# A change to a kernel

A Trainium2 kernel in raw Bass. Each change is traced through the code before it is run; then its result is given, and at the end why.

## The inputs

The reference program's inputs, by name, type and shape:

~~~text
x: float32 [4, 512, 128]
ctx_1024: float32 [4, 32, 128]
mask_BxS2_bk0: bool [4, 32]
mask_BxSxS2_if1: int32 [4, 512, 32]
g_xattn: float32 [4]
g_ffn: float32 [4]
L0_xattn_Wq: float32 [128, 128]
L0_xattn_bq: float32 [128]
L0_xattn_Wk: float32 [128, 128]
L0_xattn_bk: float32 [128]
L0_xattn_Wv: float32 [128, 128]
L0_xattn_bv: float32 [128]
L0_xattn_Wo: float32 [128, 128]
L0_xattn_bo: float32 [128]
L0_ffn_weight: float32 [128, 128]
L0_ffn_bias: float32 [128]
L0_ffn_delta_w: float32 [128, 4]
L0_ffn_delta_act: float32 [1]
L1_xattn_Wq: float32 [128, 128]
L1_xattn_bq: float32 [128]
L1_xattn_Wk: float32 [128, 128]
L1_xattn_bk: float32 [128]
L1_xattn_Wv: float32 [128, 128]
L1_xattn_bv: float32 [128]
L1_xattn_Wo: float32 [128, 128]
L1_xattn_bo: float32 [128]
L1_ffn_Wr: float32 [128, 8]
L1_ffn_br: float32 [8]
L1_ffn_W1: float32 [8, 128, 512]
L1_ffn_b1: float32 [8, 512]
L1_ffn_g1: float32 [8, 512]
L1_ffn_be1: float32 [8, 512]
L1_ffn_W2: float32 [8, 512, 128]
L1_ffn_b2: float32 [8, 128]
L1_ffn_g2: float32 [8, 128]
L1_ffn_be2: float32 [8, 128]
L2_xattn_ln1_g: float32 [128]
L2_xattn_ln1_b: float32 [128]
L2_xattn_ln2_g: float32 [128]
L2_xattn_ln2_b: float32 [128]
L2_xattn_Wq: float32 [128, 1024]
L2_xattn_Wkv: float32 [128, 2048]
L2_xattn_Wo: float32 [1024, 128]
L2_ffn_w_ln1: float32 [128]
L2_ffn_Wq: float32 [128, 1024]
L2_ffn_Wkva: float32 [128, 48]
L2_ffn_Wkvb: float32 [16, 512]
L2_ffn_Wo: float32 [1024, 128]
L2_ffn_w_ln2: float32 [128]
L2_ffn_Wgate: float32 [128, 8]
L2_ffn_expert_bias: float32 [8]
L2_ffn_Wg: float32 [8, 128, 64]
L2_ffn_Wu: float32 [8, 128, 64]
L2_ffn_Wd: float32 [8, 64, 128]
L2_ffn_sWg: float32 [1, 128, 64]
L2_ffn_sWu: float32 [1, 128, 64]
L2_ffn_sWd: float32 [1, 64, 128]
L3_xattn_rms_scale: float32 [128]
L3_xattn_q_w: float32 [4, 128, 32]
L3_xattn_kv_w: float32 [2, 1, 128, 32]
L3_xattn_out_w: float32 [4, 32, 128]
L3_ffn_gate_w: float32 [64, 128]
L3_ffn_gate_bias: float32 [64]
L3_ffn_eg_w: float32 [64, 64, 128]
L3_ffn_eu_w: float32 [64, 64, 128]
L3_ffn_ed_w: float32 [64, 128, 64]
L3_ffn_sg_w: float32 [128, 128]
L3_ffn_su_w: float32 [128, 128]
L3_ffn_sd_w: float32 [128, 128]
~~~

## The kernel

This version passes the check below. Parts that the changes do not touch are left out, as marked.

~~~python
import concourse.bass as bass
from concourse import mybir
from collections import namedtuple
from contextlib import ExitStack
import numpy as np
FP32 = mybir.dt.float32
BF16 = mybir.dt.bfloat16
I32 = mybir.dt.int32
ALU = mybir.AluOpType
ACT = mybir.ActivationFunctionType
AX = mybir.AxisListType
P = 128
B, S, D = 4, 512, 128
T = S // P
K = 32
NK2 = S + K
E8 = 8
F1 = 512
FC = F1 // P
H1, HD1 = 16, 8
H2, HD2 = 16, 64
PAIRS = H2 * HD2 // P
LAT, ROPE, NOPE = 16, 32, 32
H3, HD3 = 4, 32
E3, I3, GRP = 64, 64, 8
CH3 = E3 * I3 // 512
SH3 = 128
LN_EPS = 1e-5
BIG = 3.0e38
# ... lines 30 to 32 left out
FP4_MAX = 6.0
ROUND_MAGIC = 1.5 * 2.0 ** 22
# ... lines 35 to 41 stand in the diff
            for n in names:
                if n not in sem_sets[parity]:
# ... lines 44 to 50 left out
        def sb(name, shape, dt=FP32):
            return ctx.enter_context(nc.sbuf_tensor(name, shape, dt))
# ... lines 53 to 55 left out
        def chained(eng, sem, start=0):
            count = [start]
            def link(instruction):
                count[0] += 1
# ... lines 60 to 75 stand in the diff
            if len(shape) == 3:
                v = v.rearrange("p (a b) -> p a b", a=shape[1])
# ... lines 78 to 178 stand in the diff
        mka = sb("mka", [P, 2, 64])
        mkb = sb("mkb", [P, 2, 64])
        mvo = sb("mvo", [P, 4, D])
        scale3 = sb("scale3", [P, 1])
        wq3b = sb("wq3b", [P, H3, HD3])
        wk3a = sb("wk3a", [P, H3, HD3])
# ... lines 185 to 191 stand in the diff
        cap3 = sb("cap3", [P, K])
# ... lines 193 to 199 stand in the diff
        kt0 = sb("kt0", [P, K])
        vt0 = sb("vt0", [P, K])
# ... lines 202 to 212 left out
        mv = sb("mv", [P, T, 2])
        rstd = sb("rstd", [P, T])
        rtmp = sb("rtmp", [P, T])
# ... lines 216 to 222 stand in the diff
        red = sb("red", [P, T * H1])
        red2 = sb("red2", [P, T * H1])
        qtt = part(region_b, 0, [P, PAIRS, S])
        ktt = part(region_a, 5 * H2 * HD2, [P, PAIRS, NK2])
# ... lines 227 to 232 stand in the diff
        psum_of = sb("psum_of", [P, T * H2])
        rinv = sb("rinv", [P, T * H2])
        latv = sb("latv", [P, T, 2 * LAT])
# ... lines 236 to 250 left out
        ysb = sb("ysb", [P, 2, T, D])
# ... lines 252 to 256 left out
        def fp4_quantise(link, xb, groups, exp2_d, work, amax, scale):
            n = xb.shape[1]
            wide = [P, n, 32]
# ... lines 260 to 273 left out
        b1_parts = part(region_c, 2048, [E8, 3, F1 // 2]).bitcast(BF16)
        w2_gained = nc.dram_tensor("w2_gained", (P, E8 * FC, D), FP32, kind="Internal").ap()
        s = sems(0, "zeroed", "loaded", "act", "dve", "pool", "pe", "rows", "wq_ready", "w2_scaled")
# ... lines 277 to 289 stand in the diff
                sp.wait_ge(s.w2_scaled, 1)
                sp.dma_start(w2_gained, w2).then_inc(s.w2_scaled, 16)
                sp.wait_ge(s.w2_scaled, 17)
            @block.scalar
            def _(act):
                act.wait_ge(s.loaded, 16 * n_loads)
# ... lines 296 to 315 left out
            def _(pe):
                pe.wait_ge(s.loaded, 16 * n_loads)
# ... lines 318 to 326 left out
                for e in range(E8):
                    for c in range(FC):
                        mm = nc.tensor.matmul(bank(4 + e // 4)[:, 128 * (e % 4):128 * (e % 4) + 128],
                                              be1[:, FC * e + c:FC * e + c + 1].broadcast_to([P, P]),
                                              w2[:, FC * e + c, :], start=(c == 0), stop=(c == FC - 1))
                mm.then_inc(s.pe, 1)
                pe.wait_ge(s.wq_ready, 1)
# ... lines 334 to 340 stand in the diff
                nc.gpsimd.tensor_scalar(bq1s[:, :], bq1[:, :], float(HD1) ** -0.5, None, ALU.mult)
                nc.gpsimd.tensor_scalar(wq0s[:, :], bq0[:, :], float(D) ** -0.5, None, ALU.mult)
                nc.gpsimd.tensor_scalar(wgate2[:, :], wgate2[:, :], wl2[:, 0:1], None, ALU.mult)
# ... lines 344 to 353 left out
                nc.gpsimd.tensor_copy(b1_parts[:, 2, :], resid).then_inc(s.rows, 1)
            @block.vector
            def _(dve):
# ... lines 357 to 364 left out
                dve.wait_ge(s.loaded, 16 * n_loads)
# ... lines 366 to 368 left out
                nc.vector.tensor_scalar(scale3[:, :], rs3[:, :], 1.0, None, ALU.add).then_inc(s.wq_ready, 1)
# ... lines 370 to 386 left out
                for h in range(H3):
# ... lines 388 to 390 left out
                    nc.vector.tensor_scalar(wv3[:, h, :], wkv3[:, 1, :], scale3[:, 0:1], None, ALU.mult)
                dve.wait_ge(s.pe, 3)
                nc.vector.tensor_tensor(bias2[:, :], psum[:, 4 * 512:6 * 512], b2, ALU.add)
# ... lines 394 to 404 stand in the diff
                nc.vector.bn_stats(stats[:, t, :], src[:, t, :]).then_inc(s.stat, 1)
            for t in range(T):
                dve.wait_ge(s.stat, t + 1)
                nc.vector.bn_aggr(mv[:, t, :], stats[:, t, :]).then_inc(s.mv, 1)
# ... lines 409 to 425 stand in the diff
                nc.vector.tensor_scalar(dst[:, t, :], x[:, t, :], mv[:, t, 0:1], scale[:, t:t + 1],
                                        ALU.subtract, ALU.mult).then_inc(sem, 1)
        def transpose_tokens(pe, s, src, dst):
            for t in range(T):
                pe.wait_ge(s.xn, t + 1)
                mm = nc.tensor.transpose(dst[:, P * t:P * (t + 1)], src[:, t, :], ident[:, :])
            mm.then_inc(s.xt, 1)
        def softmax_vector(dve, link, s, psum_view, cap, g, j=0, stage=None):
# ... lines 434 to 448 left out
        def top2_vector(dve, link, s, logits, bias):
            l8, e8, c8 = lg[:, :, 0:8], lge[:, :, 0:8], comb[:, :, 0:8]
            wide = [P, T, 8]
# ... lines 452 to 455 left out
            nc.vector.tensor_tensor(e8, l8, m8[:, :, 0:1].broadcast_to(wide), ALU.subtract).then_inc(s.gshift, 1)
# ... lines 457 to 462 left out
        c0 = sems(1, "loaded", "proj", "kv", "blk", "vo", "cstat", "cn", "ct", "cact", "cdve", "cpool", "cap", "capchain", "kvx")
# ... lines 464 to 473 left out
        def context_block(b):
            s = c0
            with nc.Block() as block:
# ... lines 477 to 512 left out
                def _(act):
                    for j, (dst, bias) in enumerate(((kt0, bk0), (vt0, bv0), (kt1, bk1), (vt1, bv1))):
                        act.wait_ge(s.proj, 4)
                        nc.scalar.activation(dst[:, :], bank(0)[:, K * j:K * j + K], ACT.Identity,
                                             bias=bias[:, 0:1]).then_inc(s.kv, 1)
# ... lines 518 to 528 left out
                def _(pool):
# ... lines 530 to 542 left out
                    for dst, src in ((kblk3, kt3[:, 0, :]), (vblk3, vt3[:, :])):
                        nc.gpsimd.tensor_tensor(dst[:, :, :], over(src, 1, [P, H3, K]),
                                                over(hmask3[:, :], 2, [P, H3, K]), ALU.mult).then_inc(s.blk, 1)
                @block.vector
                def _(dve):
                    link = chained(dve, s.cdve)
                    dve.wait_ge(s.loaded, 80)
                    nc.vector.bn_stats(stats[0:K, 0, :], ctx_tok[:, :]).then_inc(s.cstat, 1)
                    dve.wait_ge(s.cstat, 1)
                    nc.vector.bn_aggr(mv[0:K, 0, :], stats[0:K, 0, :]).then_inc(s.cstat, 1)
# ... lines 553 to 562 left out
                    nc.vector.tensor_scalar(ctx_n[:, 0, :], ctx_tok[:, :], hr[0:K, 1, 0:1], None, ALU.mult).then_inc(s.cn, 1)
# ... lines 564 to 570 left out
                    nc.vector.tensor_tensor(kt3[:, 0, :], kt3[:, 0, :], kt3[:, 1, :], ALU.add).then_inc(s.kvx, 1)
        def small_attention(s, layer, rstd_eps, heads, scale):
# ... lines 573 to 575 left out
            with nc.Block() as block:
                @block.sync
                def _(sp):
# ... lines 579 to 585 stand in the diff
                    norm_rstd(pool, s, rstd_eps)
                @block.vector
                def _(dve):
# ... lines 589 to 591 left out
                    if layer == 3:
                        dve.wait_ge(s.q, 2)
                        nc.vector.tensor_tensor(qt[:, :], bank(1), cosq3[:, :], ALU.mult).then_inc(s.cosm, 1)
                        nc.vector.tensor_tensor(pt[:, 0, :], bank(2), sinq3[:, :], ALU.mult).then_inc(s.cosm, 1)
                        dve.wait_ge(s.cosm, 2)
                        nc.vector.tensor_tensor(qt[:, :], qt[:, :], pt[:, 0, :], ALU.add).then_inc(s.qt, 1)
# ... lines 598 to 605 left out
                def _(act):
                    act.wait_ge(s.xt, 1)
                    nc.scalar.activation(xnt[:, :], bank(0), ACT.Copy).then_inc(s.xnt, 1)
                    if layer == 0:
                        act.wait_ge(s.q, 1)
                        nc.scalar.activation(qt[:, :], bank(1), ACT.Identity, bias=wq0s[:, 0:1],
                                             scale=scale).then_inc(s.qt, 1)
                    softmax_exp(act, s, g)
                    act.wait_ge(s.pt, 1)
                    nc.scalar.activation(pt[0:width, 0, :], bank(4)[0:width, :], ACT.Copy).then_inc(s.pts, 1)
                @block.tensor
                def _(pe):
                    transpose_tokens(pe, s, xn, bank(0))
                    pe.wait_ge(s.xnt, 1)
                    if layer == 0:
                        nc.tensor.matmul(bank(1), wq0[:, :], xnt[:, :], start=True, stop=True).then_inc(s.q, 1)
# ... lines 622 to 679 left out
        def attention_1():
            s = a1
            with nc.Block() as block:
# ... lines 683 to 723 left out
                def _(pe):
# ... lines 725 to 736 left out
                    for t in range(T):
# ... lines 738 to 743 left out
                        mm.then_inc(s.pt, 1)
# ... lines 745 to 751 left out
        def moe_1():
            s = f1
            n_items = E8 * T
            with nc.Block() as block:
# ... lines 756 to 760 left out
                def _(pool):
# ... lines 762 to 765 left out
                    def hidden(i):
                        pool.wait_ge(s.hmv, i + 1)
                        link(nc.gpsimd.tensor_scalar(hr[:, i % 2, 0:1], hmv[:, i % 2, 1:2], LN_EPS, None, ALU.add))
                        if i >= 2:
# ... lines 770 to 790 stand in the diff
                    nc.scalar.activation(xnt[:, :], bank(0), ACT.Copy).then_inc(s.xnt, 1)
# ... lines 792 to 794 left out
                    nc.scalar.activation(gate_t, bank(7)[0:E8, :], ACT.Copy).then_inc(s.gts, 1)
# ... lines 796 to 805 left out
                    def relu_rows(e):
                        act.wait_ge(s.yb, e + 1)
# ... lines 808 to 820 stand in the diff
                    norm_stats(dve, s, x)
                    norm_apply(dve, s, 2, rstd, xn, s.xn)
# ... lines 823 to 826 left out
                    def hidden(i):
                        dve.wait_ge(s.relu, i + 1)
                        nc.vector.bn_stats(hstat[:, i % 2, :], hsb[:, i % 2, :]).then_inc(s.hstat, 1)
                        dve.wait_ge(s.hstat, i + 1)
                        nc.vector.bn_aggr(hmv[:, i % 2, :], hstat[:, i % 2, :]).then_inc(s.hmv, 1)
# ... lines 832 to 837 left out
                    def rows_bias(e):
                        dve.wait_ge(s.y, T * (e + 1))
                        if e >= 2:
                            dve.wait_ge(s.acc, e - 1)
                        nc.vector.tensor_tensor(ysb[:, e % 2, :, :], bank(5 + e % 2).rearrange("p (t d) -> p t d", t=T),
                                                over(bias2[:, D * e:D * e + D], 1, [P, T, D]), ALU.add).then_inc(s.yb, 1)
                    def rows_stats(e):
                        dve.wait_ge(s.yrelu, e + 1)
                        for t in range(T):
                            nc.vector.bn_stats(stats[:, t, :], yr[:, e % 2, t, :]).then_inc(s.ystat, 1)
                        if e >= 1:
                            dve.wait_ge(s.yrstd, e)
                        for t in range(T):
                            dve.wait_ge(s.ystat, T * e + t + 1)
                            nc.vector.bn_aggr(mv[:, t, :], stats[:, t, :]).then_inc(s.ymv, 1)
                    def rows_norm(e):
                        dve.wait_ge(s.yrstd, e + 1)
# ... lines 855 to 872 stand in the diff
                @block.tensor
                def _(pe):
# ... lines 875 to 890 left out
                    def hidden(i):
                        e, t = i // T, i % T
                        if i >= 2:
                            pe.wait_ge(s.relu, i - 1)
                        nc.tensor.matmul(bank(1 + i % 2), xnt[:, P * t:P * (t + 1)], w1[:, e, :],
                                         start=True, stop=False)
                        nc.tensor.matmul(bank(1 + i % 2), pick[:, e, :], b1_rows[:, :],
                                         start=False, stop=True).then_inc(s.h, 1)
# ... lines 899 to 926 left out
        def attend(s, spec):
            n_items = H2 * T
# ... lines 929 to 939 left out
            def gpsimd(pool):
                for h in range(H2):
# ... lines 942 to 946 left out
                    lo = 64 * (h % 2)
                    nc.gpsimd.tensor_copy(qpad[lo:lo + 64, h % 2, :], qtt[lo:lo + 64, h // 2, :]).then_inc(s.qp, 1)
            def tensor(pe):
# ... lines 950 to 976 left out
                def values(i):
# ... lines 978 to 985 left out
                    lo = spec.vw * (h % per)
# ... lines 987 to 1004 left out
            def vector(dve):
# ... lines 1006 to 1009 left out
                def normalise(i):
# ... lines 1011 to 1013 left out
                    row = psb[:, i % 3, 0:keys(i)]
# ... lines 1015 to 1060 left out
        def attention_2():
# ... lines 1062 to 1075 left out
            with nc.Block() as block:
                @block.sync
                def _(sp):
                    clear_set(sp, 1)
                @block.gpsimd
# ... lines 1081 to 1087 stand in the diff
                def _(pe):
                    transpose_tokens(pe, s, xn, bank(7))
# ... lines 1090 to 1100 left out
                    for n in range(10):
                        k, half = n // 2, n % 2
                        rows = P if k < 4 else K
# ... lines 1104 to 1108 left out
                    pe.wait_ge(s.ev_act, PAIRS)
                    pe.wait_ge(s.ev_dve, PAIRS + 1)
# ... lines 1111 to 1113 left out
                def _(act):
                    act.wait_ge(s.xt, 1)
                    nc.scalar.activation(kvt[:, 0:S], bank(7), ACT.Identity, bias=lb2[:, 0:1],
                                         scale=lg2[:, 0:1]).then_inc(s.xnt, 1)
                    for c in range(PAIRS):
                        act.wait_ge(s.pq, 2 + 2 * c)
                        nc.scalar.activation(qtt[:, c, :], bank((2 * c) % 4), ACT.Copy,
                                             scale=float(HD2) ** -0.5).then_inc(s.ev_act, 1)
                    for n in range(10):
                        k, half = n // 2, n % 2
                        rows = P if k < 4 else K
                        act.wait_ge(s.pq, 2 + 2 * PAIRS + n)
# ... lines 1126 to 1128 left out
                                             ACT.Copy).then_inc(s.vq, 1)
                    heads.scalar(act)
# ... lines 1131 to 1137 stand in the diff
                        dve.wait_ge(s.pq, 3 + 2 * c)
                        nc.vector.tensor_copy(ktt[:, c, 0:S], bank((2 * c + 1) % 4)).then_inc(s.ev_dve, 1)
# ... lines 1140 to 1143 left out
        def attention_2f():
# ... lines 1145 to 1153 left out
            with nc.Block() as block:
                @block.sync
                def _(sp):
                    clear_set(sp, 0)
# ... lines 1158 to 1163 stand in the diff
                        dst = ktt[:, 0, 0:S] if n == 0 else qtt[:, n - 1, :]
                        nc.gpsimd.tensor_tensor(dst, dst, pt[:, n % 2, :], ALU.add).then_inc(s.rot, 1)
                    pool.wait_ge(s.rot, PAIRS + 1)
                    heads.gpsimd(pool)
                @block.tensor
                def _(pe):
# ... lines 1170 to 1185 left out
                    pe.wait_ge(s.rot, PAIRS + 1)
# ... lines 1187 to 1193 left out
                                         ACT.Copy).then_inc(s.latv, 1)
                    heads.scalar(act)
# ... lines 1196 to 1202 stand in the diff
                        if n >= 2:
                            dve.wait_ge(s.rot, n - 1)
# ... lines 1205 to 1210 stand in the diff
                    dve.wait_ge(s.y, 1)
                    dve.wait_ge(s.y1, T)
                    nc.vector.tensor_tensor(y1[:, :, :], xn[:, :, :], bank(0).rearrange("p (t d) -> p t d", t=T),
                                            ALU.add).then_inc(s.y1, 1)
# ... lines 1215 to 1217 left out
        def swiglu_items(s, items, layer):
            n_items = len(items)
# ... lines 1220 to 1257 left out
            def scalar(act):
# ... lines 1259 to 1264 left out
                def copy(i):
                    it = items[i]
                    rows = min(P, it.w)
# ... lines 1268 to 1306 left out
        def moe_2():
            s = e2
            items = []
# ... lines 1310 to 1315 left out
            work = swiglu_items(s, items, 2)
# ... lines 1317 to 1360 left out
        def moe_3(b):
            s = e3
            items = []
# ... lines 1364 to 1371 left out
            work = swiglu_items(s, items, 3)
# ... lines 1373 to 1449 left out
def kernel(**inputs):
# ... lines 1451 to 1457 left out
    cos2 = np.concatenate([np.cos(ang), np.ones((32, S))], axis=0)
    sin2 = np.concatenate([np.sin(ang), np.zeros((32, S))], axis=0)
    timescale = 10000.0 ** (2.0 / HD3 * np.arange(HD3 // 2))
# ... lines 1461 to 1508 stand in the diff
        arr = np.ascontiguousarray(arr)
# ... lines 1510 to 1515 stand in the diff
~~~

## The check

Each version is built for the chip and then run in the instruction-level simulator with its race detector on. The run must end, and the outputs must be finite and agree with the reference within bounds. A version can fail by a data race, a semaphore race, a deadlock, NaN or inf, wrong values, a read of memory that it has not written, or a refusal by the build. The simulator fills memory that was never written with NaN and refuses most reads of bytes that still belong to an earlier tile.

## Change 1, to the kernel above

~~~diff
--- before.py
+++ after.py
@@ -35,7 +35,7 @@
 LN2 = float(np.log(2.0))
 def record(**fields):
     return namedtuple("Record", fields)(**fields)
-def flamingo_kernel(nc, a, out):
+def flamingo_kernel(nc, a, at, early_at, out):
     with ExitStack() as ctx:
         sem_sets = ({}, {})
         def sems(parity, *names):
@@ -60,16 +60,6 @@
                 instruction.then_inc(sem, 1)
                 eng.wait_ge(sem, count[0])
             return link
-        loads = []
-        def resident(name, shape, src, dt=FP32):
-            t = sb("w_" + name, shape, dt)
-            loads.append((t[:], src))
-            return t
-        def column(name, key):
-            return resident(name, [P, 1], a[key].rearrange("(p o) -> p o", o=1))
-        def row_on_all(name, key, n, pattern=None):
-            src = a[key] if pattern is None else a[key].rearrange(pattern)
-            return resident(name, [P, n], src.partition_broadcast(P))
         def part(region, offset, shape):
             n = int(np.prod(shape[1:]))
             v = region[0:shape[0], offset:offset + n]
@@ -78,101 +68,57 @@
             if len(shape) == 4:
                 v = v.rearrange("p (a b c) -> p a b c", a=shape[1], b=shape[2])
             return v
-        def early(region, offset, name, shape, src):
-            v = part(region, offset, shape)
-            loads.append((v, src))
-            return v
+        weights = sb("weights", [P, a["weights"].shape[1]])
+        def resident(name, *shape):
+            offset, rows = at[name]
+            return part(weights, offset, [rows, *shape])
         region_a = sb("region_a", [P, 5 * H2 * HD2 + PAIRS * NK2])
         region_b = sb("region_b", [P, PAIRS * S])
         region_c = sb("region_c", [P, T * H2 * HD2])
-        ident = resident("ident", [P, P], a["c_ident"])
-        causal = resident("causal", [P, P], a["c_causal"])
-        cos2 = resident("cos2", [P, S], a["c_cos2"])
-        sin2 = resident("sin2", [P, S], a["c_sin2"])
-        cosq3 = resident("cosq3", [P, S], a["c_cosq3"])
-        sinq3 = resident("sinq3", [P, S], a["c_sinq3"])
-        cosk3 = resident("cosk3", [P, K], a["c_cosk3"])
-        sink3 = resident("sink3", [P, K], a["c_sink3"])
-        hmask1 = resident("hmask1", [P, H1], a["c_hmask1"])
-        hmask3 = resident("hmask3", [P, H3], a["c_hmask3"])
-        gates = resident("gates", [P, 2, 4], a["gates"].partition_broadcast(P))
-        wq0 = resident("wq0", [P, P], a["L0_xattn_Wq"])
-        wk0 = resident("wk0", [P, P], a["L0_xattn_Wk"])
-        wv0 = resident("wv0", [P, P], a["L0_xattn_Wv"])
-        wo0 = resident("wo0", [P, P], a["L0_xattn_Wo"])
-        bq0 = column("bq0", "L0_xattn_bq")
-        bk0 = column("bk0", "L0_xattn_bk")
-        bv0 = column("bv0", "L0_xattn_bv")
-        bo0 = row_on_all("bo0", "L0_xattn_bo", D)
-        fw0 = resident("fw0", [P, T, 32], a["L0_ffn_weight"].rearrange("o (g k) -> o g k", k=32))
-        fb0 = row_on_all("fb0", "L0_ffn_bias", D)
-        dw0 = resident("dw0", [P, 4], a["L0_ffn_delta_w"])
-        da0 = row_on_all("da0", "L0_ffn_delta_act", 1)
-        wq1 = resident("wq1", [P, P], a["L1_xattn_WqT"])
-        wk1 = resident("wk1", [P, P], a["L1_xattn_WkT"])
-        wv1 = resident("wv1", [P, P], a["L1_xattn_WvT"])
-        wo1 = resident("wo1", [P, P], a["L1_xattn_WoT"])
-        bq1 = column("bq1", "L1_xattn_bq")
-        bk1 = column("bk1", "L1_xattn_bk")
-        bv1 = column("bv1", "L1_xattn_bv")
-        bo1 = row_on_all("bo1", "L1_xattn_bo", D)
-        wr1 = resident("wr1", [P, E8], a["L1_ffn_Wr"])
-        br1 = row_on_all("br1", "L1_ffn_br", E8)
+        def early(name, *shape):
+            offset, rows = early_at[name]
+            return part(region_b, offset, [rows, *shape])
+        ident, causal = resident("ident", P), resident("causal", P)
+        cos2, sin2 = resident("cos2", S), resident("sin2", S)
+        cosq3, sinq3 = resident("cosq3", S), resident("sinq3", S)
+        cosk3, sink3 = resident("cosk3", K), resident("sink3", K)
+        hmask1, hmask3 = resident("hmask1", H1), resident("hmask3", H3)
+        gates = resident("gates", 2, 4)
+        wq0, wk0, wv0, wo0 = (resident(n, P) for n in ("wq0", "wk0", "wv0", "wo0"))
+        bq0, bk0, bv0, bo0 = resident("bq0", 1), resident("bk0", 1), resident("bv0", 1), resident("bo0", D)
+        fw0, fb0, dw0, da0 = resident("fw0", 4, 32), resident("fb0", D), resident("dw0", 4), resident("da0", 1)
+        wq1, wk1, wv1, wo1 = (resident(n, P) for n in ("wq1", "wk1", "wv1", "wo1"))
+        bq1, bk1, bv1, bo1 = resident("bq1", 1), resident("bk1", 1), resident("bv1", 1), resident("bo1", D)
+        wr1, br1 = resident("wr1", E8), resident("br1", E8)
+        g1, be1 = resident("g1", E8 * FC), resident("be1", E8 * FC)
+        g2, be2 = resident("g2", E8 * D), resident("be2", D)
+        lg1, lb1, lg2, lb2 = (resident(n, 1) for n in ("lg1", "lb1", "lg2", "lb2"))
+        wq2, wkv2, wo2 = resident("wq2", H2 * HD2), resident("wkv2", 2 * H2 * HD2), resident("wo2", PAIRS, D)
+        wl1, wl2 = resident("wl1", 1), resident("wl2", 1)
+        mkva = resident("mkva", LAT + ROPE)
+        mkvb = resident("mkvb", 4, 4, 2 * LAT)
+        wgate2, bgate2 = resident("wgate2", E8), resident("bgate2", E8)
+        wg2, wu2, wd2 = resident("wg2", E8, 64), resident("wu2", E8, 64), resident("wd2", 4, D)
+        sgu2, sd2 = resident("sgu2", 2, 64), resident("sd2", D)
+        rs3, wq3, wkv3, wo3 = resident("rs3", 1), resident("wq3", H3, HD3), resident("wkv3", 2, HD3), resident("wo3", D)
+        gw3, gb3 = resident("gw3", E3), resident("gb3", E3)
+        ed3, sgu3, sd3 = resident("ed3", CH3 * 4, D), resident("sgu3", 2, SH3), resident("sd3", D)
+        b1, pick_f, b2 = early("b1", F1), early("pick", E8, P), early("b2", E8 * D)
+        mq2, mqt2 = early("mq2", H2, HD2), early("mqt2", 4, D)
+        mwo = resident("mwo", 4, D)
         w1 = part(region_a, 0, [P, E8, F1])
-        b1 = early(region_b, 0, "b1", [E8, F1], a["L1_ffn_b1"])
-        pick_f = early(region_b, 512, "pick", [3 * E8, E8, P], a["c_pick"])
-        g1 = resident("g1", [P, E8 * FC], a["L1_ffn_g1T"])
-        be1 = resident("be1", [P, E8 * FC], a["L1_ffn_be1T"])
-        w2 = early(region_a, E8 * F1, "w2", [P, E8 * FC, D], a["L1_ffn_W2"].rearrange("e (c p) d -> p (e c) d", p=P))
-        b2 = early(region_b, 1536, "b2", [P, E8 * D], a["L1_ffn_b2"].rearrange("e d -> (e d)").partition_broadcast(P))
-        g2 = row_on_all("g2", "L1_ffn_g2", E8 * D, "e d -> (e d)")
-        be2 = resident("be2", [E8, D], a["L1_ffn_be2"])
-        lg1 = column("lg1", "L2_xattn_ln1_g")
-        lb1 = column("lb1", "L2_xattn_ln1_b")
-        lg2 = column("lg2", "L2_xattn_ln2_g")
-        lb2 = column("lb2", "L2_xattn_ln2_b")
-        wq2 = resident("wq2", [P, H2 * HD2], a["L2_xattn_Wq"])
-        wkv2 = resident("wkv2", [P, 2 * H2 * HD2], a["L2_xattn_Wkv"])
-        wo2 = resident("wo2", [P, PAIRS, D], a["L2_xattn_Wo"].rearrange("(c p) d -> p c d", p=P))
-        wl1 = column("wl1", "L2_ffn_w_ln1")
-        wl2 = column("wl2", "L2_ffn_w_ln2")
-        mq2 = early(region_b, 2560, "mq2", [P, H2, HD2], a["L2_ffn_Wq"].rearrange("d (h k) -> d h k", k=HD2))
-        mqt2 = early(region_b, 3584, "mqt2", [P, 4, D], a["L2_ffn_WqT_nope"])
-        mkva = resident("mkva", [P, LAT + ROPE], a["L2_ffn_Wkva"])
-        mkvb = sb("w_mkvb", [P, 4, 4, 2 * LAT])
-        for g in range(4):
-            for j in range(4):
-                loads.append((mkvb[32 * j:32 * j + 32, g, j, 0:LAT], a["L2_ffn_WkvbT"][4 * g + j]))
-        mwo = early(region_c, 3584, "mwo", [P, 4, D], a["L2_ffn_Wo_nope"])
-        wgate2 = resident("wgate2", [P, E8], a["L2_ffn_Wgate"])
-        bgate2 = row_on_all("bgate2", "L2_ffn_expert_bias", E8)
-        wg2 = resident("wg2", [P, E8, 64], a["L2_ffn_Wg"].rearrange("e c i -> c e i"))
-        wu2 = resident("wu2", [P, E8, 64], a["L2_ffn_Wu"].rearrange("e c i -> c e i"))
-        wd2 = resident("wd2", [P, 4, D], a["L2_ffn_Wd"].rearrange("(c e) i d -> (e i) c d", e=2))
-        sgu2 = sb("w_sgu2", [P, 2, 64])
-        loads.append((sgu2[:, 0, :], a["L2_ffn_sWg"].rearrange("e c i -> (e c) i")))
-        loads.append((sgu2[:, 1, :], a["L2_ffn_sWu"].rearrange("e c i -> (e c) i")))
-        sd2 = resident("sd2", [64, D], a["L2_ffn_sWd"].rearrange("e i d -> (e i) d"))
-        rs3 = column("rs3", "L3_xattn_rms_scale")
-        wq3 = resident("wq3", [P, H3, HD3], a["L3_xattn_q_w"].rearrange("n d h -> d n h"))
-        wkv3 = resident("wkv3", [P, 2, HD3], a["L3_xattn_kv_w"].rearrange("c k d h -> d (c k) h"))
-        wo3 = resident("wo3", [P, D], a["L3_xattn_out_w"].rearrange("n h d -> (n h) d"))
-        gw3 = resident("gw3", [P, E3], a["L3_ffn_gate_wT"])
-        gb3 = row_on_all("gb3", "L3_ffn_gate_bias", E3)
+        w2 = part(region_a, E8 * F1, [P, E8 * FC, D])
         eg3 = part(region_a, 0, [P, CH3, 512])
         eu3 = part(region_a, CH3 * 512, [P, CH3, 512])
-        ed3 = resident("ed3", [P, CH3 * 4, D], a["L3_ffn_edT"])
-        sgu3 = resident("sgu3", [P, 2, SH3], a["L3_ffn_sguT"])
-        sd3 = resident("sd3", [SH3, D], a["L3_ffn_sdT"])
         gate = sb("gate", [P, 2, 4])
         neg_half = sb("neg_half", [P, T])
-        pick = sb("pick", [3 * E8, E8, P], BF16)
+        pick = sb("pick", [P, E8, P], BF16)
         wq0s = sb("wq0s", [P, 1])
         bq1s = sb("bq1s", [P, 1])
         exp2_w = sb("exp2_w", [P, 4])
         exp2_a = sb("exp2_a", [P, 1])
         wqt0 = sb("wqt0", [P, D])
-        b1_rows = sb("b1_rows", [3 * E8, F1], BF16)
+        b1_rows = sb("b1_rows", [P, F1], BF16)
         bias2 = sb("bias2", [P, E8 * D])
         mqa = sb("mqa", [P, H2, 64])
         mqb = sb("mqb", [P, H2, 64])
@@ -185,7 +131,6 @@
         wk3b = sb("wk3b", [P, H3, HD3])
         wv3 = sb("wv3", [P, H3, HD3])
         x = sb("x", [P, T, D])
-        mask1 = sb("mask1", [P, T, K], I32)
         mask0 = sb("mask0", [P, K], I32)
         cap0 = sb("cap0", [P, K])
         cap1 = sb("cap1", [P, T, K])
@@ -193,7 +138,7 @@
         work = sb("work", [P, T * D])
         acc = part(work, 0, [P, T, D])
         captmp = part(work, 0, [P, T, K])
-        ctx_tok = sb("ctx_tok", [K, D])
+        ctx_tok = part(work, 3 * T * K, [K, D])
         ctx_t = sb("ctx_t", [P, K])
         ctx_n = part(work, T * K, [K, 2, D])
         ctx_nt = sb("ctx_nt", [P, K])
@@ -216,7 +161,7 @@
         rstd2 = sb("rstd2", [P, T])
         xn = sb("xn", [P, T, D])
         xnt = sb("xnt", [P, S])
-        qt = sb("qt", [P, S])
+        qt = part(region_b, 0, [P, S])
         big = part(region_c, 0, [P, T, 512])
         probs = part(region_c, T * 512, [P, T, 512])
         pt = sb("pt", [P, 2, 512])
@@ -227,6 +172,7 @@
         kvt = sb("kvt", [P, NK2])
         vtok = part(region_a, 0, [P, 5, H2 * HD2])
         aot = part(region_c, 0, [P, PAIRS, S])
+        mask1 = part(pt[:, 0, :], 0, [P, T, K]).bitcast(I32)
         psb = sb("psb", [P, 3, NK2])
         ptb = sb("ptb", [P, 2, 5, P])
         nmax = sb("nmax", [P, T * H2])
@@ -277,13 +223,17 @@
         big_r = big[:, 0, 0:P].rearrange("p (g k) -> p g k", k=32)
         big_r2 = big[:, 1, 0:P].rearrange("p (g k) -> p g k", k=32)
         with nc.Block() as block:
-            n_loads = len(loads)
+            n_loads = 8
+            third = a["weights"].shape[1] // 6
             @block.sync
             def _(sp):
+                sp.dma_start(region_b[:, :], a["early"]).then_inc(s.loaded, 16)
+                for j in range(6):
+                    lo, hi = third * j, (third * (j + 1) if j < 5 else a["weights"].shape[1])
+                    sp.dma_start(weights[:, lo:hi], a["weights"][:, lo:hi]).then_inc(s.loaded, 16)
+                sp.dma_start(w2, a["w2"]).then_inc(s.loaded, 16)
+                sp.wait_ge(s.rows, 1)
                 sp.wait_ge(s.zeroed, 1)
-                for dst, src in loads:
-                    sp.dma_start(dst, src).then_inc(s.loaded, 16)
-                sp.wait_ge(s.rows, 1)
                 for j in range(3):
                     sp.dma_start(b1_rows[E8 * j:E8 * (j + 1), :], b1_parts[:, j, :]).then_inc(s.rows, 16)
                 sp.wait_ge(s.rows, 49)
@@ -334,7 +284,7 @@
                 nc.tensor.transpose(bank(2)[:, 0:P], big[:, 0, 0:P], ident[:, :]).then_inc(s.wq_ready, 1)
             @block.gpsimd
             def _(pool):
-                nc.gpsimd.memset(mkvb[:, :, :, :], 0.0).then_inc(s.zeroed, 1)
+                nc.gpsimd.memset(b1_rows[:, :], 0.0).then_inc(s.zeroed, 1)
                 nc.gpsimd.memset(neg_half[:, :], -0.5)
                 pool.wait_ge(s.loaded, 16 * n_loads)
                 nc.gpsimd.tensor_scalar(rtmp[:, 0:1], wl1[:, :], 0.125, None, ALU.mult).then_inc(s.pool, 1)
@@ -394,11 +344,11 @@
                 nc.vector.tensor_tensor(w2[:, :, :], w2[:, :, :], over(g1[:, :], 2, [P, E8 * FC, D]),
                                         ALU.mult).then_inc(s.w2_scaled, 1)
         def load_experts_1(sp, sem):
-            sp.dma_start(w1, a["L1_ffn_W1"].rearrange("e d f -> d e f")).then_inc(sem, 16)
+            sp.dma_start(w1, a["w1"]).then_inc(sem, 16)
             sp.dma_start(w2, w2_gained).then_inc(sem, 16)
         def load_experts_3(sp, sem):
-            sp.dma_start(eg3, a["L3_ffn_egT"]).then_inc(sem, 16)
-            sp.dma_start(eu3, a["L3_ffn_euT"]).then_inc(sem, 16)
+            sp.dma_start(eg3, a["eg3"]).then_inc(sem, 16)
+            sp.dma_start(eu3, a["eu3"]).then_inc(sem, 16)
         NORM = ("stat", "mv", "rstd", "xn", "xt", "xnt")
         def norm_stats(dve, s, src):
             for t in range(T):
@@ -409,17 +359,13 @@
         def norm_rstd(pool, s, second_eps=None):
             pool.wait_ge(s.mv, T)
             link = chained(pool, s.rstd)
-            link(nc.gpsimd.tensor_scalar(rtmp[:, :], mv[:, :, 1], LN_EPS, None, ALU.add))
             if second_eps is None:
+                link(nc.gpsimd.tensor_scalar(rtmp[:, :], mv[:, :, 1], LN_EPS, None, ALU.add))
                 nc.gpsimd.tensor_tensor(rstd[:, :], rtmp[:, :], neg_half[:, :], ALU.pow).then_inc(s.rstd, 1)
-                return 2
-            link(nc.gpsimd.tensor_tensor(rstd[:, :], rtmp[:, :], neg_half[:, :], ALU.pow))
-            link(nc.gpsimd.tensor_tensor(rtmp[:, :], rstd[:, :], rstd[:, :], ALU.mult))
-            link(nc.gpsimd.tensor_tensor(rtmp[:, :], rtmp[:, :], mv[:, :, 1], ALU.mult))
-            link(nc.gpsimd.tensor_scalar(rtmp[:, :], rtmp[:, :], second_eps, None, ALU.add))
-            link(nc.gpsimd.tensor_tensor(rtmp[:, :], rtmp[:, :], neg_half[:, :], ALU.pow))
-            nc.gpsimd.tensor_tensor(rstd2[:, :], rtmp[:, :], rstd[:, :], ALU.mult).then_inc(s.rstd, 1)
-            return 7
+                return
+            link(nc.gpsimd.tensor_scalar(rtmp[:, :], mv[:, :, 1], 1.0 + second_eps, second_eps * LN_EPS,
+                                         ALU.mult, ALU.add))
+            nc.gpsimd.tensor_tensor(rstd2[:, :], rtmp[:, :], neg_half[:, :], ALU.pow).then_inc(s.rstd, 1)
         def norm_apply(dve, s, steps, scale, dst, sem):
             dve.wait_ge(s.rstd, steps)
             for t in range(T):
@@ -579,7 +525,7 @@
                     clear_set(sp, 1 if layer == 0 else 0)
                     if layer == 0:
                         load_experts_1(sp, experts_1)
-                steps = 2 if rstd_eps is None else 7
+                steps = 2
                 scale_t = rstd if rstd_eps is None else rstd2
                 @block.gpsimd
                 def _(pool):
@@ -770,21 +716,23 @@
                             pool.wait_ge(s.hn, i - 1)
                         nc.gpsimd.tensor_tensor(hr[:, i % 2, 1:2], hr[:, i % 2, 0:1], neg_half[:, 0:1],
                                                 ALU.pow).then_inc(s.hrstd, 1)
-                    def rows(e):
+                    def rows_scale(e):
                         pool.wait_ge(s.ymv, T * (e + 1))
                         link(nc.gpsimd.tensor_scalar(rtmp[:, :], mv[:, :, 1], LN_EPS, None, ALU.add))
                         link(nc.gpsimd.tensor_tensor(rtmp[:, :], rtmp[:, :], neg_half[:, :], ALU.pow))
                         nc.gpsimd.tensor_tensor(rstd2[:, :], rtmp[:, :], comb[:, :, e], ALU.mult).then_inc(s.yrstd, 1)
+                    def rows_sum(e):
                         pool.wait_ge(s.yn, T * (e + 1))
                         y = ysb[:, e % 2, :, :]
                         link(nc.gpsimd.tensor_tensor(y, y, over(g2[:, D * e:D * e + D], 1, [P, T, D]), ALU.mult))
                         nc.gpsimd.tensor_tensor(acc[:, :, :], acc[:, :, :], y, ALU.add).then_inc(s.acc, 1)
                         pool.wait_ge(s.acc, e + 1)
-                    for i in range(n_items):
-                        hidden(i)
-                        if i % T == T - 1 and i >= T:
-                            rows(i // T - 1)
-                    rows(E8 - 1)
+                    for i in range(n_items + 6):
+                        if i < n_items:
+                            hidden(i)
+                        for lag, stage in ((4, rows_scale), (5, rows_sum)):
+                            if i >= T + lag and (i - lag) % T == 0:
+                                stage((i - lag) // T - 1)
                 @block.scalar
                 def _(act):
                     act.wait_ge(s.xt, 1)
@@ -808,13 +756,13 @@
                         if e >= 2:
                             act.wait_ge(s.yn, T * (e - 1))
                         nc.scalar.activation(yr[:, e % 2, :, :], ysb[:, e % 2, :, :], ACT.Relu).then_inc(s.yrelu, 1)
-                    for i in range(n_items + 3):
+                    for i in range(n_items + 4):
                         if i < n_items:
                             relu_hidden(i)
                         if 1 <= i <= n_items:
                             copy_hidden(i - 1)
-                        if i >= T + 2 and (i - 2) % T == 0:
-                            relu_rows((i - 2) // T - 1)
+                        if i >= T + 3 and (i - 3) % T == 0:
+                            relu_rows((i - 3) // T - 1)
                 @block.vector
                 def _(dve):
                     link = chained(dve, s.dve)
@@ -855,18 +803,14 @@
                         for t in range(T):
                             nc.vector.tensor_scalar(ysb[:, e % 2, t, :], yr[:, e % 2, t, :], mv[:, t, 0:1],
                                                     rstd2[:, t:t + 1], ALU.subtract, ALU.mult).then_inc(s.yn, 1)
-                    for i in range(n_items + 4):
+                    for i in range(n_items + 6):
                         if i < n_items:
                             hidden(i)
                         if 1 <= i <= n_items:
                             norm_hidden(i - 1)
-                        if i >= T + 1 and (i - 1) % T == 1:
-                            pass
-                        if i >= T + 2 and (i - 2) % T == 0:
-                            rows_bias((i - 2) // T - 1)
-                            rows_stats((i - 2) // T - 1)
-                        if i >= T + 3 and (i - 3) % T == 0:
-                            rows_norm((i - 3) // T - 1)
+                        for lag, stage in ((3, rows_bias), (4, rows_stats), (5, rows_norm)):
+                            if i >= T + lag and (i - lag) % T == 0:
+                                stage((i - lag) // T - 1)
                     dve.wait_ge(s.acc, E8)
                     nc.vector.scalar_tensor_tensor(out=x[:, :, :], in0=acc[:, :, :], scalar=gate[:, 1, 1:2],
                                                    in1=x[:, :, :], op0=ALU.mult, op1=ALU.add)
@@ -1081,7 +1025,7 @@
                 def _(pool):
                     nc.gpsimd.memset(vtok[:, 4, :], 0.0).then_inc(s.zero, 1)
                     norm_rstd(pool, s, LN_EPS)
-                    pool.wait_ge(s.rstd, 7)
+                    pool.wait_ge(s.rstd, 2)
                     pool.wait_ge(s.zero, 1)
                     heads.gpsimd(pool)
                 @block.tensor
@@ -1131,7 +1075,7 @@
                 @block.vector
                 def _(dve):
                     norm_stats(dve, s, x)
-                    norm_apply(dve, s, 7, rstd2, xn, s.xn)
+                    norm_apply(dve, s, 2, rstd2, xn, s.xn)
                     dve.wait_ge(s.pq, 1)
                     nc.vector.tensor_copy(ktt[:, :, S:NK2], bank(6)[:, 0:K * PAIRS].rearrange("p (c k) -> p c k", k=K)).then_inc(s.ev_dve, 1)
                     for c in range(PAIRS):
@@ -1158,6 +1102,10 @@
                 @block.gpsimd
                 def _(pool):
                     norm_rstd(pool, s, LN_EPS)
+                    pool.wait_ge(s.rstd, 2)
+                    nc.gpsimd.tensor_scalar(rtmp[:, :], mv[:, :, 1], LN_EPS, None, ALU.add).then_inc(s.rstd, 1)
+                    pool.wait_ge(s.rstd, 3)
+                    nc.gpsimd.tensor_tensor(rstd[:, :], rtmp[:, :], neg_half[:, :], ALU.pow).then_inc(s.rstd, 1)
                     for n in range(PAIRS + 1):
                         pool.wait_ge(s.sinm, n + 1)
                         pool.wait_ge(s.cosm, n + 1)
@@ -1196,7 +1144,7 @@
                 @block.vector
                 def _(dve):
                     norm_stats(dve, s, x)
-                    norm_apply(dve, s, 7, rstd2, xn, s.xn)
+                    norm_apply(dve, s, 2, rstd2, xn, s.xn)
                     for n in range(PAIRS + 1):
                         dve.wait_ge(s.pq, n + 1)
                         dst = ktt[:, 0, 0:S] if n == 0 else qtt[:, n - 1, :]
@@ -1205,6 +1153,7 @@
                         nc.vector.tensor_tensor(dst, bank(2 * (n % 2)), cos2[:, :], ALU.mult).then_inc(s.cosm, 1)
                         nc.vector.tensor_tensor(pt[:, n % 2, :], bank(2 * (n % 2) + 1), sin2[:, :], ALU.mult).then_inc(s.sinm, 1)
                     heads.vector(dve)
+                    dve.wait_ge(s.rstd, 4)
                     for t in range(T):
                         nc.vector.tensor_scalar(xn[:, t, :], x[:, t, :], mv[:, t, 0:1], rstd[:, t:t + 1],
                                                 ALU.subtract, ALU.mult).then_inc(s.y1, 1)
@@ -1461,48 +1410,73 @@
     angq = np.tile(np.outer(1.0 / timescale, pos + K), (2 * H3, 1))
     angk = np.tile(np.outer(1.0 / timescale, np.arange(K)), (2 * H3, 1))
     rows = np.arange(P)
+    def wide(m):
+        return np.asarray(m).reshape(m.shape[0], -1)
+    def row(v):
+        return np.broadcast_to(v.reshape(1, -1), (P, v.size))
+    def col(v):
+        return v.reshape(P, 1)
+    def packed(parts, columns=None):
+        at, offset = {}, 0
+        for n, m in parts.items():
+            at[n] = (offset, m.shape[0])
+            offset += wide(m).shape[1]
+        all_of = np.zeros((P, columns or offset), f32)
+        for n, m in parts.items():
+            all_of[0:m.shape[0], at[n][0]:at[n][0] + wide(m).shape[1]] = wide(m)
+        return all_of, at
+    l0, l1, l2, l3 = ({k[3:]: v for k, v in i.items() if k.startswith(f"L{n}_")} for n in range(4))
+    mkvb = np.zeros((4, 32, 4, 4, 2 * LAT), f32)
+    for j in range(4):
+        mkvb[j, :, :, j, :LAT] = l2["ffn_Wkvb"].reshape(LAT, 4, 4, NOPE)[:, :, j].transpose(2, 1, 0)
+    weights, at = packed({
+        "ident": np.eye(P, dtype=f32),
+        "causal": np.where(rows[:, None] >= rows[None, :], 0.0, -BIG).astype(f32),
+        "cos2": np.concatenate([cos2, cos2]).astype(f32), "sin2": np.concatenate([sin2, sin2]).astype(f32),
+        "cosq3": (np.cos(angq) * HD3 ** -0.5).astype(f32), "sinq3": (np.sin(angq) * HD3 ** -0.5).astype(f32),
+        "cosk3": np.cos(angk).astype(f32), "sink3": np.sin(angk).astype(f32),
+        "hmask1": (rows[:, None] // HD1 == np.arange(H1)[None, :]).astype(f32),
+        "hmask3": (rows[:, None] // HD3 == np.arange(H3)[None, :]).astype(f32),
+        "gates": row(np.stack([i["g_xattn"], i["g_ffn"]])),
+        "wq0": l0["xattn_Wq"], "wk0": l0["xattn_Wk"], "wv0": l0["xattn_Wv"], "wo0": l0["xattn_Wo"],
+        "bq0": col(l0["xattn_bq"]), "bk0": col(l0["xattn_bk"]), "bv0": col(l0["xattn_bv"]), "bo0": row(l0["xattn_bo"]),
+        "fw0": l0["ffn_weight"], "fb0": row(l0["ffn_bias"]), "dw0": l0["ffn_delta_w"], "da0": row(l0["ffn_delta_act"]),
+        "wq1": l1["xattn_Wq"].T, "wk1": l1["xattn_Wk"].T, "wv1": l1["xattn_Wv"].T, "wo1": l1["xattn_Wo"].T,
+        "bq1": col(l1["xattn_bq"]), "bk1": col(l1["xattn_bk"]), "bv1": col(l1["xattn_bv"]), "bo1": row(l1["xattn_bo"]),
+        "wr1": l1["ffn_Wr"], "br1": row(l1["ffn_br"]),
+        "g1": l1["ffn_g1"].reshape(E8 * FC, P).T, "be1": l1["ffn_be1"].reshape(E8 * FC, P).T,
+        "g2": row(l1["ffn_g2"]), "be2": l1["ffn_be2"],
+        "lg1": col(l2["xattn_ln1_g"]), "lb1": col(l2["xattn_ln1_b"]),
+        "lg2": col(l2["xattn_ln2_g"]), "lb2": col(l2["xattn_ln2_b"]),
+        "wq2": l2["xattn_Wq"], "wkv2": l2["xattn_Wkv"], "wo2": l2["xattn_Wo"].reshape(PAIRS, P, D).transpose(1, 0, 2),
+        "wl1": col(l2["ffn_w_ln1"]), "wl2": col(l2["ffn_w_ln2"]),
+        "mkva": l2["ffn_Wkva"], "mkvb": mkvb.reshape(P, -1),
+        "mwo": l2["ffn_Wo"].reshape(4, 4, HD2, D)[:, :, :NOPE].transpose(1, 2, 0, 3).reshape(P, 4 * D),
+        "wgate2": l2["ffn_Wgate"], "bgate2": row(l2["ffn_expert_bias"]),
+        "wg2": l2["ffn_Wg"].transpose(1, 0, 2), "wu2": l2["ffn_Wu"].transpose(1, 0, 2),
+        "wd2": l2["ffn_Wd"].reshape(4, P, D).transpose(1, 0, 2),
+        "sgu2": np.concatenate([l2["ffn_sWg"][0], l2["ffn_sWu"][0]], axis=1), "sd2": l2["ffn_sWd"][0],
+        "rs3": col(l3["xattn_rms_scale"]), "wq3": l3["xattn_q_w"].transpose(1, 0, 2),
+        "wkv3": l3["xattn_kv_w"][:, 0].transpose(1, 0, 2), "wo3": l3["xattn_out_w"].reshape(P, D),
+        "gw3": l3["ffn_gate_w"].T, "gb3": row(l3["ffn_gate_bias"]),
+        "ed3": l3["ffn_ed_w"].reshape(E3 // 2, 2, D, I3).transpose(1, 3, 0, 2).reshape(P, -1),
+        "sgu3": np.concatenate([l3["ffn_sg_w"].T, l3["ffn_su_w"].T], axis=1), "sd3": l3["ffn_sd_w"].T,
+    })
+    early, early_at = packed({
+        "b1": l1["ffn_b1"], "b2": row(l1["ffn_b2"]), "mq2": l2["ffn_Wq"],
+        "pick": np.concatenate([np.repeat(np.tile(np.eye(E8, dtype=f32), (3, 1))[:, :, None], P, axis=2),
+                                np.zeros((P - 3 * E8, E8, P), f32)]),
+        "mqt2": l2["ffn_Wq"].reshape(D, 4, 4, HD2)[..., :NOPE].transpose(2, 3, 1, 0).reshape(P, 4 * D),
+    }, PAIRS * S)
     arrays = {
-        "c_ident": np.eye(P, dtype=f32),
-        "c_causal": np.where(rows[:, None] >= rows[None, :], 0.0, -BIG).astype(f32),
-        "c_cos2": np.concatenate([cos2, cos2]).astype(f32), "c_sin2": np.concatenate([sin2, sin2]).astype(f32),
-        "c_cosq3": (np.cos(angq) * HD3 ** -0.5).astype(f32), "c_sinq3": (np.sin(angq) * HD3 ** -0.5).astype(f32),
-        "c_cosk3": np.cos(angk).astype(f32), "c_sink3": np.sin(angk).astype(f32),
-        "c_hmask1": (rows[:, None] // HD1 == np.arange(H1)[None, :]).astype(f32),
-        "c_pick": np.repeat(np.tile(np.eye(E8, dtype=f32), (3, 1))[:, :, None], P, axis=2),
-        "c_hmask3": (rows[:, None] // HD3 == np.arange(H3)[None, :]).astype(f32),
-        "gates": np.stack([i["g_xattn"], i["g_ffn"]]),
+        "weights": weights, "early": early,
+        "w1": l1["ffn_W1"].transpose(1, 0, 2),
+        "w2": l1["ffn_W2"].reshape(E8 * FC, P, D).transpose(1, 0, 2),
+        "eg3": l3["ffn_eg_w"].reshape(CH3, 512, D).transpose(2, 0, 1),
+        "eu3": l3["ffn_eu_w"].reshape(CH3, 512, D).transpose(2, 0, 1),
         "x": i["x"], "ctx_1024": i["ctx_1024"], "ctx_t": i["ctx_1024"].transpose(0, 2, 1),
         "mask_keys": i["mask_BxS2_bk0"].astype(np.int32), "mask_BxSxS2_if1": i["mask_BxSxS2_if1"],
     }
-    for n in ("Wq", "Wk", "Wv", "Wo", "bq", "bk", "bv", "bo"):
-        arrays["L0_xattn_" + n] = i["L0_xattn_" + n]
-    for n in ("weight", "bias", "delta_w", "delta_act"):
-        arrays["L0_ffn_" + n] = i["L0_ffn_" + n]
-    for n in ("Wq", "Wk", "Wv", "Wo"):
-        arrays[f"L1_xattn_{n}T"] = i["L1_xattn_" + n].T
-        arrays[f"L1_xattn_b{n[1]}"] = i[f"L1_xattn_b{n[1]}"]
-    for n in ("Wr", "br", "W1", "b1", "W2", "b2", "g2", "be2"):
-        arrays["L1_ffn_" + n] = i["L1_ffn_" + n]
-    for n in ("g1", "be1"):
-        arrays[f"L1_ffn_{n}T"] = i["L1_ffn_" + n].reshape(E8 * FC, P).T
-    for n in ("ln1_g", "ln1_b", "ln2_g", "ln2_b", "Wq", "Wkv", "Wo"):
-        arrays["L2_xattn_" + n] = i["L2_xattn_" + n]
-    for n in ("w_ln1", "w_ln2", "Wq", "Wkva", "Wgate", "expert_bias", "Wg", "Wu", "Wd", "sWg", "sWu", "sWd"):
-        arrays["L2_ffn_" + n] = i["L2_ffn_" + n]
-    wq = i["L2_ffn_Wq"].reshape(D, 4, 4, HD2)[..., :NOPE]
-    arrays["L2_ffn_WqT_nope"] = wq.transpose(2, 3, 1, 0).reshape(P, 4, D)
-    arrays["L2_ffn_WkvbT"] = i["L2_ffn_Wkvb"].reshape(LAT, H2, NOPE).transpose(1, 2, 0)
-    wo = i["L2_ffn_Wo"].reshape(4, 4, HD2, D)[:, :, :NOPE]
-    arrays["L2_ffn_Wo_nope"] = wo.transpose(1, 2, 0, 3).reshape(P, 4, D)
-    for n in ("rms_scale", "q_w", "kv_w", "out_w"):
-        arrays["L3_xattn_" + n] = i["L3_xattn_" + n]
-    arrays["L3_ffn_gate_wT"] = i["L3_ffn_gate_w"].T
-    arrays["L3_ffn_gate_bias"] = i["L3_ffn_gate_bias"]
-    arrays["L3_ffn_egT"] = i["L3_ffn_eg_w"].reshape(CH3, 512, D).transpose(2, 0, 1)
-    arrays["L3_ffn_euT"] = i["L3_ffn_eu_w"].reshape(CH3, 512, D).transpose(2, 0, 1)
-    arrays["L3_ffn_edT"] = i["L3_ffn_ed_w"].reshape(E3 // 2, 2, D, I3).transpose(1, 3, 0, 2).reshape(P, E3 // 2, D)
-    arrays["L3_ffn_sguT"] = np.stack([i["L3_ffn_sg_w"].T, i["L3_ffn_su_w"].T], axis=1)
-    arrays["L3_ffn_sdT"] = i["L3_ffn_sd_w"].T
     nc = _bacc.Bacc("TRN2", target_bir_lowering=False, num_devices=1)
     feeds, aps = {}, {}
     for name, arr in arrays.items():
@@ -1510,6 +1484,6 @@
         feeds["in_" + name] = arr
         aps[name] = nc.dram_tensor("in_" + name, arr.shape, mybir.dt.from_np(arr.dtype), kind="ExternalInput").ap()
     out = nc.dram_tensor("out_0", (B, S, D), FP32, kind="ExternalOutput").ap()
-    flamingo_kernel(nc, aps, out)
+    flamingo_kernel(nc, aps, at, early_at, out)
     r = _run(nc, [feeds], core_ids=[0])
     return r.results[0]["out_0"]
~~~

### Trace

1. The diff in order.
   - Signature: `at, early_at` added.
   - `loads`, `column`, `row_on_all` go. `weights` is one SBUF tensor. `resident` and `early` become views.
   - `mwo` moves from `region_c` into `weights`. `pick` and `b1_rows` grow to 128 partitions.
   - `mask1` becomes a view of `pt`, `ctx_tok` of `work`, `qt` of `region_b`.
   - Setup makes 8 loads. The `mkvb` memset becomes a `b1_rows` memset, and `s.zeroed` is awaited later.
   - Expert loads read host-transposed arrays.
   - `norm_rstd` takes 2 steps in both forms. `attention_2f` computes `rstd` itself (`s.rstd` 3 and 4).
   - `moe_1`: row stages are split and delayed on Pool, ACT and DVE.
   - Host: arrays are packed.

2. Setup loads. `n_loads = 8`: one early, six slices of `weights`, one `w2`, so 128 on `s.loaded`; waiters ask `16 * n_loads` = 128. `third = a["weights"].shape[1] // 6`, and slice 5 ends at the full width, so no column is missed. Every waiter wants the full sum, and the Trainium skill says only the full count of a DMA semaphore means that the data landed; none takes an intermediate value as one load's completion.

3. Does `b1_rows` race between memset and DMA? Pool writes all 128 partitions and raises `s.zeroed`; SP does `wait_ge(s.rows, 1)` and `wait_ge(s.zeroed, 1)`, then writes rows 0 to 23 in three DMAs and waits for 49. 1 + 48 = 49. Pool's memset precedes its wait for loads, so no cycle forms. Rows 24 to 127 hold zero.

4. `pick_f` is now 128 partitions wide: 24 identity rows plus 104 zero rows. The matmul `pick[:, e, :]` by `b1_rows[:, :]` then adds 104 products 0·0. The copy from `pick_f` to `pick` is left out; whole-tensor slices on it would cover the new rows. The float64 zeros in the concatenation are assigned into an f32 array, so the dtype is unaffected.

5. Early layout. b1 512, b2 1024, mq2 8·... is `l2["ffn_Wq"]` at 1024, pick 1024, mqt2 512: the sum is 4096 = PAIRS·S, the width of `region_b`. Offsets come from the same dict on both sides. `w2` sits at 4096 to 8192 of `region_a`, whose width is 5120 + 4352 = 9472.

6. Packed values. `mkvb[j, :, :, j, :LAT]` has shape (32, 4, 16), and the right side indexes (LAT, g, k) and transposes to (k, g, l): the same element as `WkvbT[4g + j][k, l]`, zeros elsewhere as the old memset gave. `wd2` reshape(4, P, D) has row 64·e + i, matching `(c e) i d -> (e i) c d`. `sgu2` and `sgu3` concatenate on axis 1, which equals the old two planes. `wkv3[:, 0]` gives (2, D, 32) transposed to (D, 2, 32). `mwo` and `mqt2` keep the old transposes. `be2` has 8 rows, `sd2` 64. These agree.

7. Space: `mwo` adds 2048 bytes per partition; `mask1` (512), `ctx_tok` (512) and `qt` (2048) go. Partition growth of `pick` and `b1_rows` costs no bytes per partition. For these four buffers the net change is a decrease of 1024.

8. Does `ctx_tok` overlap within `work`? `captmp` takes 0 to 128, `ctx_n` 128 to 384, `ctx_tok` 3·4·32 = 384 to 512, and the width is 512. They are disjoint. `acc` covers all of it, but is used in `moe_1`, a separate block from `context_block`.

9. `mask1` occupies the first 128 words of `pt[:, 0, :]`, an I32 bitcast. The printed lines that use `pt` by name are in attention blocks, all in other blocks than the printed context code. The mask loads and cap code are left out; nothing printed in `context_block` touches `pt`.

10. `qt` at `region_b` 0 to 512. Printed writers are layer 0 and layer 3 of `small_attention`; another view, `qtt`, belongs to `attention_2` and `attention_2f`. Early data must be consumed by setup, since `qtt` covers all of `region_b`. No printed buffer overlaps `qt` while it lives; lines 202 to 212 and 236 to 250 are left out.

11. `norm_rstd` with second eps. Old: r1 = (v+e)^-½, then (v·r1² + e2)^-½·r1 = (v + e2·v + e2·e)^-½. New: v·(1+e2) + e2·e, then pow -½. Equal. Increments: one from `link` plus one, total 2; callers wait for 2 in `attention_2`, `attention_2f` and, via `steps`, `small_attention`. `rstd` is no longer written on this path; its printed later reader is in `attention_2f`.

12. `attention_2f`. Pool waits for 2 before rewriting `rtmp`, so the preceding pow has read it; then for 3. DVE has `dve.wait_ge(s.rstd, 4)` before reading `rstd`. The thresholds 2 and 4 are each met only by the ordered chain. Pool's write precedes its rotary loop, so `heads.vector` cannot block it. `mv` is not rewritten in the printed lines between.

13. `moe_1` loop ranges. DVE runs i = 0 to 37: bias(0) at 7, stats(0) at 8, norm(0) at 9; bias(7) at 35, stats(7) at 36, norm(7) at 37. Pool: scale(0) at 8, sum(0) at 9; scale(7) at 36, sum(7) at 37. ACT runs to 35: rows(0) at 7, rows(7) at 35. Each of the eight experts gets every stage once.

14. Deadlock? At i = 7 DVE gives `yb` 1 after hidden(7) and norm_hidden(6); ACT rows(0) then gives `yrelu` 1, and relu_hidden(8) follows. DVE at 8 needs relu 9, available; stats(0) gives `ymv` 4. Pool at 8 gives `hrstd` 9, then scale(0) gives `yrstd` 1. DVE at 9 runs norm(0), needing it, and gives `yn` 4; Pool at 9 runs sum(0). Middle: bias(2) at 15 waits for `acc` 1, given at Pool trip 9. ACT rows(2) at 15 waits for `yn` 4, given at DVE trip 9. PE's waits for its y banks are left out; a wait for the previous user, such as `yb` 1 before expert 2, is met at trip 7, before item 8 exists. Tail: at 36 and 37 the same chain runs without hidden work.

15. Does scale(e) overwrite `rstd2` under norm(e-1)? The old order had a `yn` wait between. New: sum(e-1) at trip 4e+5 waits for `yn` ≥ 4e, and scale(e) is at 4e+8. `rtmp` is safe too, since `yn` follows `yrstd`. `mv`: stats(e) waits for `yrstd` e before bn_aggr, and norm(e-1) stands earlier on DVE's queue, which the skill calls strict FIFO, than the bn_stats whose `ystat` is awaited before bn_aggr. `ysb` is guarded by `acc`, `yr` by `yn`.

16. Forecast. No fault is found on the printed lines. The riskiest new access is the scale/norm pair on `rstd2`, closed by `pool.wait_ge(s.yn, T * (e + 1))` in `rows_sum`. Residual doubt rests on left-out users of `region_b`, `pt` and `pick`. The version is expected to pass.

Verdict before the run: it passes the check (chance of passing: 80 in 100).

### Result

The version passed the check.

## Why change 1 passed

A near version was refused by the build:

~~~text
AssertionError: ran out of SBUF while allocating tensor ysb (dt.float32[128, 2, 4, 128]); need 4096B, have 3472B (base=225872, top=229344)
  line 1487, in kernel: flamingo_kernel(nc, aps, at, early_at, out)
  line 197, in flamingo_kernel: ysb = sb("ysb", [P, 2, T, D])
  line 52, in sb: return ctx.enter_context(nc.sbuf_tensor(name, shape, dt))
~~~

From that version to this one:

~~~diff
--- before.py
+++ after.py
@@ -132,5 +132,4 @@
         wv3 = sb("wv3", [P, H3, HD3])
         x = sb("x", [P, T, D])
-        mask1 = sb("mask1", [P, T, K], I32)
         mask0 = sb("mask0", [P, K], I32)
         cap0 = sb("cap0", [P, K])
@@ -140,5 +139,5 @@
         acc = part(work, 0, [P, T, D])
         captmp = part(work, 0, [P, T, K])
-        ctx_tok = sb("ctx_tok", [K, D])
+        ctx_tok = part(work, 3 * T * K, [K, D])
         ctx_t = sb("ctx_t", [P, K])
         ctx_n = part(work, T * K, [K, 2, D])
@@ -163,5 +162,5 @@
         xn = sb("xn", [P, T, D])
         xnt = sb("xnt", [P, S])
-        qt = sb("qt", [P, S])
+        qt = part(region_b, 0, [P, S])
         big = part(region_c, 0, [P, T, 512])
         probs = part(region_c, T * 512, [P, T, 512])
@@ -174,4 +173,5 @@
         vtok = part(region_a, 0, [P, 5, H2 * HD2])
         aot = part(region_c, 0, [P, PAIRS, S])
+        mask1 = part(pt[:, 0, :], 0, [P, T, K]).bitcast(I32)
         psb = sb("psb", [P, 3, NK2])
         ptb = sb("ptb", [P, 2, 5, P])
~~~

The place that could most easily break is SBUF space, since packing moves `mwo` out of `region_c` into `weights`, which costs 512 words or 2048 bytes per partition. The near version kept `mask1`, `ctx_tok` and `qt` as tensors of their own, and the message says that `ysb` needs 4096 bytes with 3472 left: 624 short. The three lines that differ free 512 + 512 + 2048 = 3072 bytes, so 6544 remain at `ysb` and about 2,400 after it. The rule comes from the message: every `sb` allocation must fit below the printed top.

Freed space is sound only if the new views never share live bytes. `ctx_tok = part(work, 3 * T * K, [K, D])` takes words 384 to 512 of `work`, after `captmp` (0 to 128) and `ctx_n` (128 to 384). `qt = part(region_b, 0, [P, S])` lies under `qtt` and the early weights, but its printed writers are in `small_attention`, whose block is separate from those using `qtt`. `mask1` lies in `pt[:, 0, :]`, whose printed users by that name are attention blocks, not `context_block`. Those lines are partly left out; the passing run, with the race detector on, found no conflict there.

On a chip. No chip run of this version is shown, and a pass in the simulator leaves that open.

The trace in hindsight. The forecast was right. Step 7 meets the point that the near version's message shows: 2048 bytes added, 3072 removed, for these buffers a net fall of 1024. Steps 8 to 10 close the aliases that pay for it.

Step 4 is false at "The float64 zeros in the concatenation": the code writes `np.zeros((P - 3 * E8, E8, P), f32)`, so they are f32 already; its conclusion stands.

Steps 4, 9, 10 and 14 rested on left-out lines: the copy into `pick`, the mask loads, other users of `region_b`, and PE's waits for the y banks, where "such as `yb` 1" is a guess. The pass settles these doubts for the simulator: no race, unwritten read or deadlock was reported.

To carry over. When a change moves a weight out of a shared region into resident SBUF, add up the bytes gained and freed per partition, then check that each buffer turned into a view has a word range or a lifetime apart from the region's other users.
